# A change to a kernel

A Trainium2 kernel in raw Bass for eight cores. Each change is traced through the code before it is run; then its result is given, and at the end why.

## The inputs

From the reference program:

~~~python
kernel_name = 'mk_seq_preln_d1_jaxref_4096_63f434'
def setup_inputs(seed: int = 0):
    np.random.seed(seed)
    _w = jnp.asarray
    def _L0_attn_setup():
        import jax, jax.numpy as jnp
        import numpy as np
        HIDDEN = 4096
        NHQ = 32
        NHKV = 8
        HEAD_DIM = HIDDEN // NHQ
        THETA = 10000.0
        def _rope(x, theta_base):
            b, h, s, d = x.shape
            inv_freq = 1.0 / theta_base ** (jnp.arange(0, d, 2, dtype=jnp.float32)[:d // 2] / d)
            freqs = jnp.arange(s, dtype=jnp.float32)[:, None] * inv_freq[None, :]
            cos = jnp.cos(freqs).astype(x.dtype)
            sin = jnp.sin(freqs).astype(x.dtype)
            x1, x2 = (x[..., :d // 2], x[..., d // 2:])
            return jnp.concatenate([x1 * cos - x2 * sin, x2 * cos + x1 * sin], axis=-1)
        key = jax.random.key(seed)
        ks = jax.random.split(key, 5)
        std = 1.0 / np.sqrt(HIDDEN)
        x = jax.random.normal(ks[0], (2, 2048, HIDDEN), dtype=jnp.float32)
        Wq = jax.random.normal(ks[1], (HIDDEN, HIDDEN), dtype=jnp.float32) * std
        Wk = jax.random.normal(ks[2], (HIDDEN, NHKV * HEAD_DIM), dtype=jnp.float32) * std
        Wv = jax.random.normal(ks[3], (HIDDEN, NHKV * HEAD_DIM), dtype=jnp.float32) * std
        Wo = jax.random.normal(ks[4], (HIDDEN, HIDDEN), dtype=jnp.float32) * std
        return {'x': x, 'Wq': Wq, 'Wk': Wk, 'Wv': Wv, 'Wo': Wo}
    _L0_attn_in = _L0_attn_setup()
    def _L0_ffn_setup():
        import jax, jax.numpy as jnp
        import numpy as np
        LORA_R = 16
        SCALE = 16.0 / np.sqrt(16.0)
        NUM_EXPERTS = 4
        TOP_K = 2
        IN_F = 4096
        OUT_F = 4096
        key = jax.random.key(seed)
        k_x, k_a, k_b, k_r = jax.random.split(key, 4)
        x = jax.random.normal(k_x, (2, 2048, IN_F), dtype=jnp.float32)
        A = jax.random.normal(k_a, (NUM_EXPERTS, LORA_R, IN_F), dtype=jnp.float32) * (1.0 / np.sqrt(IN_F))
        B = jax.random.normal(k_b, (NUM_EXPERTS, OUT_F, LORA_R), dtype=jnp.float32) * 0.02
        Wr = jax.random.normal(k_r, (NUM_EXPERTS, IN_F), dtype=jnp.float32) * 0.02
        return {'x': x, 'A': A, 'B': B, 'Wr': Wr}
    _L0_ffn_in = _L0_ffn_setup()
    _d = {
        "L0_attn_x": _L0_attn_in["x"],
        "L0_attn_Wq": _L0_attn_in["Wq"],
        "L0_attn_Wk": _L0_attn_in["Wk"],
        "L0_attn_Wv": _L0_attn_in["Wv"],
        "L0_attn_Wo": _L0_attn_in["Wo"],
        "L0_ffn_A": _L0_ffn_in["A"],
        "L0_ffn_B": _L0_ffn_in["B"],
        "L0_ffn_Wr": _L0_ffn_in["Wr"],
    }
    _x0 = _d["L0_attn_x"]
    _d["L0_attn_x"] = jax.random.normal(jax.random.fold_in(jax.random.key(seed), 1), (8, 2048, 4096), dtype=_x0.dtype)
    del _x0
    return _d
~~~

## The kernel

This version passes the check below. Parts that the changes do not touch are left out, as marked.

~~~python
import numpy as np
import ml_dtypes
import concourse.bass as bass
import concourse.mybir as mybir
from concourse.bass_utils import run_bass_kernel_spmd
BFNP = ml_dtypes.bfloat16
F32 = mybir.dt.float32
F32R = mybir.dt.float32r
BF16 = mybir.dt.bfloat16
AX = mybir.AxisListType.X
OP = mybir.AluOpType
AF = mybir.ActivationFunctionType
NEG_SHIFT = -16.0
EPS = 1e-5
D = 4096
S = 2048
NCH = D // 128
NKV = 8
NG = 4
NT = S // 128
NE = 4
R = 16
ER = NE * R
EW = ER + NE + 1
SCL = float(1.0 / np.sqrt(128.0))
GQ = (1, 2, 3, 0)
TILES = tuple(4 * g + jl for g in range(NG) for jl in (3, 2, 1, 0))
STEPS = [(tp, j, i) for tp, j in enumerate(TILES) for i in range(j + 1)]
NSTEP = len(STEPS)
ENDS = [sum(j + 1 for j in TILES[:tp + 1]) - 1 for tp in range(NT)]
ONES_AT = {ENDS[tp] + 3: tp for tp in range(NT)}
OUT_AT = {ENDS[tp] + 5: tp for tp in range(NT)}
NTICK = NSTEP + 5
def stage_units(k):
    q = [(k, "Q", h, g) for h in range(4) for g in GQ]
    if k == 0:
        return [(k, c, 0, g) for g in range(NG) for c in "KV"] + q
    return q + [(k, c, 0, g) for c in "KV" for g in range(NG)]
UNITS = [u for k in range(NKV) for u in stage_units(k)]
NU = len(UNITS)
UNIT_NO = {u: n for n, u in enumerate(UNITS)}
ROPED = [u for u in UNITS if u[1] != "V"]
ROPE_NO = {u: n for n, u in enumerate(ROPED)}
HEADS = []
for u in UNITS:
    if u[:3] not in HEADS:
        HEADS.append(u[:3])
HEAD_NO = {hd: n for n, hd in enumerate(HEADS)}
FIRST_UNIT = {hd: min(n for n, u in enumerate(UNITS) if u[:3] == hd) for hd in HEADS}
FINAL_UNIT = {hd: max(n for n, u in enumerate(UNITS) if u[:3] == hd) for hd in HEADS}
NBLK = 4 * len(HEADS)
def ropes_ready(k, g):
    need = [(k, "K", 0, gg) for gg in range(g + 1)] + [(k, "Q", h, g) for h in range(4)]
    return max(ROPE_NO[u] for u in need) + 1
def adds_of(tp):
    return max(1, TILES[tp])
ADDS_THROUGH = [sum(adds_of(t) for t in range(tp + 1)) for tp in range(NT)]
ADDS_STAGE = ADDS_THROUGH[-1]
def adds_at(step):
    k, s = divmod(step, NSTEP)
    tp, j, i = STEPS[s]
    before = ADDS_THROUGH[tp] - adds_of(tp)
    return k * ADDS_STAGE + before + max(1, i)
def blk_slot(b):
    return b if b < 8 else (b - 8) % 7
def blk_fill(b):
    return sum(1 for x in range(b + 1) if blk_slot(x) == blk_slot(b))
def unit_ticks(n):
    k, pos = divmod(n, 24)
    if n < 24 or (n < NU and pos >= 16):
        return 0, 0, 0
    if n < NU:
        return k - 1, NTICK * pos // 16, NTICK * (pos + 1) // 16
    u = n - NU
    first = 0 if u == 0 else min(NTICK, 16 + 5 * (u - 1))
    return 7, first, min(NTICK, 16 + 5 * u)
def by_dve(n):
    return 2 + n % 2
def evacs_dve(n):
    return sum(by_dve(m) for m in range(n))
def evacs_act(n):
    return 4 * n - evacs_dve(n)
NH = 39
NW = 3
NOUT = 8
NPU = NG * 32
def deltas_in(u):
    g, j = divmod(u, 32)
    if g == 0 or j < 2 or j > 10:
        return range(0)
    a = 0 if j == 2 else 2 + 4 * (j - 3)
    return range((g - 1) * 32 + a, (g - 1) * 32 + min(32, 2 + 4 * (j - 2)))
def build_program():
    nc = bass.Bass("TRN2", target_bir_lowering=False)
    x_d = nc.dram_tensor("x", [S, D], F32, kind="ExternalInput").ap()
    xt_d = nc.dram_tensor("xt", [NG, 32, 128, 512], F32, kind="ExternalInput").ap()
    wqkv_d = nc.dram_tensor("wqkv", [NKV, 6, 128, D], F32, kind="ExternalInput").ap()
    wo_d = nc.dram_tensor("wo", [32, 128, D], F32, kind="ExternalInput").ap()
    awr_d = nc.dram_tensor("awr", [128, NCH * EW], F32, kind="ExternalInput").ap()
    bcat_d = nc.dram_tensor("bcat", [128, D // 2], F32, kind="ExternalInput").ap()
    cost_d = nc.dram_tensor("cost", [128, S], F32, kind="ExternalInput").ap()
    sint_d = nc.dram_tensor("sint", [128, S], F32, kind="ExternalInput").ap()
    iden_d = nc.dram_tensor("iden", [128, 128], BF16, kind="ExternalInput").ap()
    idenf_d = nc.dram_tensor("idenf", [EW, EW], F32, kind="ExternalInput").ap()
    tri_d = nc.dram_tensor("tri", [128, 128], BF16, kind="ExternalInput").ap()
    out_d = nc.dram_tensor("out", [NG, 32, 128, 512], F32, kind="ExternalOutput").ap()
    wos_d = nc.dram_tensor("wos", [32, 128, D], BF16, kind="Internal").ap()
    ao_d = nc.dram_tensor("aod", [NG, 128, 28 * 512], BF16, kind="Internal").ap()
    backing_h = nc.sbuf_tensor("backing", [128, 212800], mybir.dt.uint8).__enter__()
    base_addr = nc.lookup_mloc(backing_h).addr
    def at(name, cols, dtype, off):
        size = 2 if dtype == BF16 else 4
        assert off + cols * size <= 212800 and off % 4 == 0
        return nc.alloc_sbuf_tensor_at(name, [128, cols], dtype, offset=base_addr + off)
    XQ = 131072
    EO = XQ + 28672
    KO = EO + 4096
    TO = KO + 8192
    WR = TO + 16384
    ES = WR + 14336
    RC = ES + 4096
    TT = RC + 2048
    CO = TT + 2048
    xnT = at("xnT", NG * NCH * 512, BF16, 0)
    qslot = {(0, 0): at("q_0", 2048, BF16, XQ)}
    qslot[(1, 0)] = qslot[(0, 0)]
    for par in range(2):
        for g in range(1, NG):
            qslot[(par, g)] = at(f"q{par}_{g}", 2048, BF16, XQ + 4096 * (1 + 3 * par + g - 1))
    stage_off = [XQ, XQ + 16384, 3 * 32768, 3 * 32768 + 16384]
    xs = [at(f"xs{i}", D, F32, o) for i, o in enumerate(stage_off)]
    xsn = [at(f"xsn{i}", D if i < 3 else 2 * D, BF16, o) for i, o in enumerate(stage_off)]
    ering = [at(f"e{i}", 512, BF16, EO + 1024 * i) for i in range(4)]
    kt = at("kt", S, BF16, KO)
    vt = at("vt", S, BF16, KO + 4096)
    cost = at("cost_sb", S, F32, TO)
    sint = at("sint_sb", S, F32, TO + 8192)
    wblk = [at(f"wb{i}", 1024, BF16, WR + 2048 * i if i < 7 else ES) for i in range(8)]
    esum = [at(f"esum{i}", 512, F32R, ES + 2048 * i) for i in range(3)]
    esumf = [t[:, :].bitcast(F32) for t in esum]
    rcp = [at(f"rcp{i}", 512, F32, ES + 2048 * i) for i in range(3)]
    tb = [at(f"t{i}", 512, BF16, TT + 1024 * i) for i in range(2)]
    onesf = at("onesf", 128, F32, TT)
    iden = at("iden_sb", 128, BF16, CO)
    tri = at("tri_sb", 128, BF16, CO + 256)
    onesr = at("onesr", 128, F32R, CO + 512)
    onesb = at("onesb", 128, BF16, CO + 1024)
    bst = at("bst", 48, F32, CO + 1280)
# ... lines 149 to 157 left out
    h_off = ([28672, 30720] + [32768 + 2048 * i for i in range(16)]
             + [65536 + 8192 + 2048 * i for i in range(12)]
             + [3 * 32768 + 28672, 3 * 32768 + 30720] + [WR + 2048 * i for i in range(7)])
    h_free = ([UNIT_NO[(7, "V", 0, 0)]] * 2 + [UNIT_NO[(7, "V", 0, 1)]] * 16
              + [UNIT_NO[(7, "V", 0, 2)]] * 12 + [NU - 1] * 9)
    h = [at(f"h{i}", 512, F32, o) for i, o in enumerate(h_off)]
    wob = [at(f"wo{i}", D, BF16, o) for i, o in enumerate([TO, TO + 8192, 65536])]
    AQ = XQ + 4096
# ... lines 166 to 171 left out
    idenf = at("idenf_sb", EW, F32, AQ + 4416 + 7168 + 288)
    bcat = at("bcat_sb", D // 2, BF16, EO)
    midsb = at("midsb", 512, F32, KO)
    gcm = at("gcm", 272, F32, KO + 2048)
# ... lines 176 to 179 left out
    bank = [nc.psum_tensor(f"bank{i}", [128, 512], F32).__enter__()[:, :] for i in range(8)]
    pbank, sbank, obank = bank[0:2], bank[2:4], bank[4:6]
    nbank, mbank = bank[6], bank[7]
    def obank_no(t):
        return (4, 5, 7)[t % NT % 3] if t < 7 * NT else 4 + t % 2
    def obank_of(t):
        return bank[obank_no(t)]
    def obank_before(t):
        return max([x for x in range(max(0, t - NT), t) if obank_no(x) == obank_no(t)], default=-1)
    lnbank = [b.bitcast(BF16) for b in bank[2:6]]
    mbank_bf = mbank.bitcast(BF16)
    dbank = bank[2:6]
    def sem(name):
        return nc.semaphore(name).__enter__()
# ... lines 194 to 196 left out
    s_awr, s_bcat = sem("awr_in"), sem("bcat_in")
    s_x = [sem(f"x{i}_in") for i in range(4)]
    s_w = [sem(f"w{i}_in") for i in range(8)]
    s_conv = [sem(f"wo_kept{i}") for i in range(4)]
# ... lines 201 to 208 left out
    s_prj, s_blk = sem("unit_done"), sem("block_used")
    s_rr, s_rope = sem("rope_products"), sem("rope_done")
    s_vT, s_vtp, s_ve = sem("vT_evac"), sem("v_transposed"), sem("v_evac")
    s_sc, s_ex, s_tri_v, s_pv, s_es = (sem("scores_done"), sem("exp_done"), sem("tri_done"),
                                       sem("pv_done"), sem("rowsum_add"))
    s_n, s_ln, s_rcp, s_ao = sem("rowsum_bcast"), sem("rowsum_ln"), sem("rowsum_rcp"), sem("ao_done")
# ... lines 215 to 221 left out
    s_dl, s_la = sem("delta_mm"), sem("delta_add")
    def qhead(k, g, hh, p0=0, p1=128):
        return qslot[(k % 2, g)][p0:p1, hh * 512:(hh + 1) * 512]
    def qtile(k, g, jl):
        return qslot[(k % 2, g)][:, :].rearrange("p (h t) -> p h t", t=512)[
            :, :, jl * 128:(jl + 1) * 128]
    def heads4(ap):
        return ap.rearrange("p (h q) -> p h q", q=128)
    def xchunk(g, ci):
        if g == NG - 1:
            return xnT[:, g * NCH * 512:(g + 1) * NCH * 512].rearrange(
                "p (j c) -> p j c", j=4)[:, :, ci * 128:(ci + 1) * 128]
        return heads4(xnT[:, (g * NCH + ci) * 512:(g * NCH + ci + 1) * 512])
    def xnT_place(n, q):
        g, jl = divmod(n, 4)
        if g == NG - 1:
            c0 = g * NCH * 512 + jl * D + q * 1024
            return heads4(xnT[:, c0:c0 + 1024])
        return xnT[:, (g * NCH + q * 8) * 512:(g * NCH + q * 8 + 8) * 512].rearrange(
            "p (a t) -> p a t", t=512)[:, :, jl * 128:(jl + 1) * 128]
    def x_fill(n):
        return (n % 4, n // 4 + 1) if n < 12 else ((0, 4), (1, 4), (3, 4), (0, 5))[n - 12]
    def xs_half(n, half):
        if n == 14:
            return xsn[3][:, (4096 if half else 6144) + 0:(6144 if half else 8192)]
        return xsn[x_fill(n)[0]][:, half * 2048:(half + 1) * 2048]
    GATE_OPS = 18
    def tensor_program(e):
        def tile_transposes(n, q):
            src = xs_half(n, q // 2)
            e.wait_ge(s_xn, 2 * n + 2 if n == 14 else 2 * n + q // 2 + 1)
            if n and q < by_dve(n - 1):
                e.wait_ge(s_evd, evacs_dve(n - 1) + q + 1)
            elif n:
                e.wait_ge(s_eva, evacs_act(n - 1) + q - by_dve(n - 1) + 1)
            for c in range(8):
                m = nc.tensor.transpose(lnbank[q][:, c * 128:(c + 1) * 128],
                                        src[:, (q % 2 * 8 + c) * 128:(q % 2 * 8 + c + 1) * 128],
                                        iden[:, :])
            m.then_inc(s_tp, 1)
        def score(step):
            k, s = divmod(step, NSTEP)
            tp, j, i = STEPS[s]
            g, jl = divmod(j, 4)
            if tp % 4 == 0 and i == 0:
                e.wait_ge(s_rope, ropes_ready(k, g))
            if step >= 2:
                e.wait_ge(s_ex, step - 1)
            nc.tensor.matmul(heads4(sbank[step % 2]), kt[:, i * 128:(i + 1) * 128],
                             qtile(k, g, jl), start=True, stop=True).then_inc(s_sc, 1)
        def values(step):
            k, s = divmod(step, NSTEP)
            tp, j, i = STEPS[s]
            t = k * NT + tp
            if i == 0 and obank_before(t) >= 0:
                e.wait_ge(s_ao, obank_before(t) + 1)
            if i == 0 and tp == 2 and t < 7 * NT:
                e.wait_ge(s_ve, 4 * k + 4)
            if i == 0 and tp % 4 == 0:
                e.wait_ge(s_ve, k * 4 + j // 4 + 1)
            e.wait_ge(s_ex, step + 1)
            if i == j:
                e.wait_ge(s_tri_v, t + 1)
            nc.tensor.matmul(obank_of(t), vt[:, i * 128:(i + 1) * 128], ering[step % 4][:, :],
                             start=(i == 0), stop=(i == j)).then_inc(s_pv, 1)
        def row_sums(t):
            k, tp = divmod(t, NT)
            e.wait_ge(s_es, k * ADDS_STAGE + ADDS_THROUGH[tp])
            if t:
                e.wait_ge(s_ln, t)
            nc.tensor.matmul(nbank, onesr[:, :], esum[t % 3][:, :],
                             start=True, stop=True).then_inc(s_n, 1)
        def tick(k, s):
            if s < NSTEP:
                score(k * NSTEP + s)
            if s in ONES_AT:
                row_sums(k * NT + ONES_AT[s])
            if 2 <= s < NSTEP + 2:
                values(k * NSTEP + s - 2)
        def v_transposes(n):
            k, c, hh, g = UNITS[n]
            nv = k * 4 + g
            e.wait_ge(s_vT, nv + 1)
            if nv:
                e.wait_ge(s_ve, nv)
            if k and c == "V" and g == 0:
                e.wait_ge(s_ao, k * NT)
            for a in range(4):
                m = nc.tensor.transpose(mbank_bf[:, a * 128:(a + 1) * 128],
                                        tb[nv % 2][:, a * 128:(a + 1) * 128], iden[:, :])
            m.then_inc(s_vtp, 1)
        def tick_slots(n, span):
            k, a, b = unit_ticks(n)
            at_mm = {}
            for x in range(a, b):
                at_mm.setdefault((2 * (x - a) + 1) * span // (2 * (b - a)), []).append(x)
            return k, at_mm
        def bank_free(n):
            if n < 2:
                return
            u = UNITS[n - 2]
            if u[1] == "V":
                e.wait_ge(s_vT, u[0] * 4 + u[3] + 1)
            else:
                e.wait_ge(s_rr, 3 * (ROPE_NO[u] + 1))
        def delta_pair(d):
            g, j = divmod(d, 32)
# ... lines 329 to 334 left out
            block = slice((j // 2) * 128, (j // 2 + 1) * 128)
            nc.tensor.matmul(dbank[d % 4], bcat[0:64, block], gmidT[0:64, :],
                             start=True, stop=True).then_inc(s_dl, 1)
            nc.tensor.matmul(dbank[d % 4 + 1], bcat[64:128, block], gmidT[64:128, :],
                             start=True, stop=True).then_inc(s_dl, 1)
        def mid_product(u):
            g, j = divmod(u, 32)
            e.wait_ge(s_d, u + 1)
            if u == 0:
                e.wait_ge(s_awr, 16)
            nc.tensor.matmul(mbank[0:EW, :], awr[:, j * EW:(j + 1) * EW], dring[u % 3][:, :],
                             start=(j == 0), stop=(j == 31)).then_inc(s_mid, 1)
        def shift_product(g):
            e.wait_ge(s_hb, g + 1)
            if g == 0:
                e.wait_ge(s_ve, 4 * NKV)
            else:
                e.wait_ge(s_me, g)
            nc.tensor.matmul(mbank, onesb[:, :], dring[(g * 32) % 3][:, :],
                             start=True, stop=True).then_inc(s_shm, 1)
        def column_sums():
            e.wait_ge(s_ln, NKV * NT)
            for ci in range(NCH):
                m = nc.tensor.matmul(nbank[:, 0:EW], onesb[:, :], awr[:, ci * EW:(ci + 1) * EW],
                                     start=(ci == 0), stop=(ci == NCH - 1))
            m.then_inc(s_cs, 1)
        def token_stats(g):
# ... lines 362 to 368 left out
            for t in range(4):
                nc.tensor.transpose(nbank[:, t * EW:(t + 1) * EW],
                                    midsb[0:EW, t * 128:(t + 1) * 128], idenf[0:EW, 0:EW])
            for t in range(4):
                m = nc.tensor.matmul(nbank[:, 4 * EW + t:4 * EW + t + 1],
                                     ssq[:, t * 128:(t + 1) * 128], onec[:, 0:1],
                                     start=True, stop=True)
            m.then_inc(s_st, 1)
        def gmid_transposes(g):
            e.wait_ge(s_gv, GATE_OPS * (g + 1))
            if g == 0:
                e.wait_ge(s_ex, NKV * NSTEP)
            else:
                e.wait_ge(s_la, g * 32)
            for p0 in (0, 64):
                for t in range(4):
                    m = nc.tensor.matmul(dbank[3][p0:p0 + 64, t * 128:(t + 1) * 128],
                                         gmid[:, t * 64:(t + 1) * 64], iden[:, :],
                                         start=True, stop=True)
            m.then_inc(s_gt, 1)
# ... lines 389 to 392 left out
        for n, (k, c, hh, g) in enumerate(UNITS):
# ... lines 394 to 400 left out
            for ci in range(NCH):
# ... lines 402 to 407 left out
                if ci == NCH - 1:
                    m.then_inc(s_prj, 1)
                elif final and ci % 8 == 7:
                    m.then_inc(s_blk, 1)
                for s in at_mm.get(ci, ()):
                    tick(ka, s)
# ... lines 414 to 417 left out
        for u in range(NPU):
# ... lines 419 to 428 left out
            for ci in range(NCH):
                if j == 0 and ci == 28:
                    e.wait_ge(s_ao, 7 * NT + 4 * (g + 1))
                src = aoT[g % 2][:, ci * 512:(ci + 1) * 512] if ci < 28 else qhead(7, g, ci - 28)
                m = nc.tensor.matmul(pbank[u % 2], wob[u % NW][:, ci * 128:(ci + 1) * 128], src,
# ... lines 434 to 461 left out
    def scalar_program(e):
        def normalise(n, between):
            p = n % 2
            b = x_fill(n)[0]
            e.wait_ge(s_ag, n + 1)
            nc.scalar.activation(lnv[p], agg[p][:, 1:2], AF.Ln,
                                 bias=cvals[:, 0:1]).then_inc(s_ln1, 1)
            e.wait_ge(s_ln1, 2 * n + 1)
            nc.scalar.activation(rstd[p], lnv[p], AF.Exp,
                                 scale=cvals[:, 1:2]).then_inc(s_ln1, 1)
            e.wait_ge(s_ln1, 2 * n + 2)
# ... lines 473 to 482 left out
        def evac_xnT(n):
            for q in range(by_dve(n), 4):
                e.wait_ge(s_tp, 4 * n + q + 1)
                nc.scalar.activation(xnT_place(n, q), heads4(lnbank[q]), AF.Identity).then_inc(s_eva, 1)
        def evac_vT(n):
            k, c, hh, g = UNITS[n]
            nv = k * 4 + g
            e.wait_ge(s_prj, n + 1)
            if k == 0:
                e.wait_ge(s_rope, ROPE_NO[(0, "K", 0, g)] + 1)
            else:
                e.wait_ge(s_rope, ROPE_NO[(k, "K", 0, NG - 1)] + 1)
            if nv >= 2:
                e.wait_ge(s_vtp, nv - 1)
            nc.scalar.activation(tb[nv % 2][:, :], pbank[n % 2], AF.Identity).then_inc(s_vT, 1)
        def evac_v(n):
            k, c, hh, g = UNITS[n]
            nv = k * 4 + g
            e.wait_ge(s_vtp, nv + 1)
            if k:
                e.wait_ge(s_pv, k * NSTEP)
            nc.scalar.activation(vt[:, g * 512:(g + 1) * 512], mbank_bf[:, 0:512],
                                 AF.Identity).then_inc(s_ve, 1)
        def exponentials(step):
            e.wait_ge(s_sc, step + 1)
            if step >= 4:
                e.wait_ge(s_pv, step - 3)
                e.wait_ge(s_es, adds_at(step - 4))
            nc.scalar.activation(ering[step % 4][:, :], sbank[step % 2], AF.Exp,
                                 bias=cvals[:, 3:4], scale=cvals[:, 2:3]).then_inc(s_ex, 1)
        def inverse_sums(t):
            e.wait_ge(s_n, t + 1)
            nc.scalar.activation(rcp[t % 3][:, :], nbank, AF.Ln).then_inc(s_ln, 1)
            e.wait_ge(s_ln, t + 1)
            nc.scalar.activation(rcp[t % 3][:, :], rcp[t % 3][:, :], AF.Exp, scale=-1.0).then_inc(s_rcp, 1)
        def tick(k, s):
            if s < NSTEP:
                exponentials(k * NSTEP + s)
            if s in ONES_AT:
                inverse_sums(k * NT + ONES_AT[s])
        def square(u):
            g, j = divmod(u, 32)
            e.wait_ge(s_d, u + 1)
            if j == 0:
# ... lines 527 to 535 left out
        def evac_mid(g):
            e.wait_ge(s_mid, 32 * (g + 1))
            if g:
                e.wait_ge(s_st, g)
            nc.scalar.activation(midsb[0:EW, :], mbank[0:EW, :], AF.Identity).then_inc(s_me, 1)
        def gate_rows(g):
            e.wait_ge(s_gv, GATE_OPS * g + 4)
            nc.scalar.activation(gsm[:, 16:20], gsm[:, 12:16], AF.Ln,
                                 bias=cvals[:, 0:1]).then_inc(s_gr, 1)
            e.wait_ge(s_gr, 2 * g + 1)
            nc.scalar.activation(gsm[:, 20:24], gsm[:, 16:20], AF.Exp,
                                 scale=cvals[:, 1:2]).then_inc(s_gr, 1)
            e.wait_ge(s_gv, GATE_OPS * g + 13)
            nc.scalar.activation(gsm[:, 64:80], gsm[:, 48:64], AF.Exp).then_inc(s_gx, 1)
        def evac_gmidT(g):
            e.wait_ge(s_gt, g + 1)
            if g:
                e.wait_ge(s_dl, 32 * g)
            nc.scalar.activation(gmidT[:, :], dbank[3], AF.Identity).then_inc(s_gte, 1)
        e.wait_ge(s_cv, 8)
        nc.scalar.activation(small[:, 17:18], onec, AF.Ln)
        for n in range(NT):
            def between(n=n):
                if n:
                    evac_xnT(n - 1)
            normalise(n, between)
            if n in (8, 12):
                evac_vT(UNIT_NO[(0, "V", 0, (n - 8) // 4)])
            if n in (9, 13):
                evac_v(UNIT_NO[(0, "V", 0, (n - 9) // 4)])
        evac_xnT(NT - 1)
        evac_vT(UNIT_NO[(0, "V", 0, 2)])
        evac_v(UNIT_NO[(0, "V", 0, 2)])
        evac_vT(UNIT_NO[(0, "V", 0, 3)])
        for n in range(8, NU):
            k, a, b = unit_ticks(n)
            half = (a + b) // 2
            for s in range(a, half):
                tick(k, s)
            if UNITS[n - 1][1] == "V":
                evac_v(n - 1)
            for s in range(half, b):
                tick(k, s)
            if UNITS[n][1] == "V":
                evac_vT(n)
        for u in range(NPU):
# ... lines 582 to 604 left out
    def vector_program(e):
        def stats(n):
            p = n % 2
            b, fill = x_fill(n)
            if n:
                e.wait_ge(s_x[b], 16 * fill)
                e.wait_ge(s_ag, n)
            else:
                e.wait_ge(s_xh, 16)
            for su in range(8):
                if n == 0 and su == 4:
                    e.wait_ge(s_x[b], 16)
                nc.vector.bn_stats(bst[:, 6 * su:6 * (su + 1)],
                                   xs[b][:, 512 * su:512 * (su + 1)]).then_inc(s_bn, 1)
            e.wait_ge(s_bn, 8 * (n + 1))
            if n >= 2:
                e.wait_ge(s_rs, n - 1)
            nc.vector.bn_aggr(agg[p], bst[:, :]).then_inc(s_ag, 1)
            e.wait_ge(s_ag, n + 1)
            nc.vector.tensor_scalar(nmean[p], agg[p][:, 0:1], -1.0, 0.0,
                                    OP.mult, OP.add).then_inc(s_nm, 1)
        def evac_xnT(n, q):
            e.wait_ge(s_tp, 4 * n + q + 1)
            nc.vector.tensor_copy(xnT_place(n, q), heads4(lnbank[q])).then_inc(s_evd, 1)
        def rope(n):
            k, c, hh, g = UNITS[n]
            no = ROPE_NO[UNITS[n]]
            p = pbank[n % 2]
            c0 = g * 512
            e.wait_ge(s_prj, n + 1)
            if k == 0 and c == "K":
                e.wait_ge(s_cos[g], 16)
                e.wait_ge(s_sin[g], 16)
            if no:
                e.wait_ge(s_rope, no)
            if k == 0 and c == "K" and g:
                e.wait_ge(s_vtp, g)
            elif (k == 0 and hh == 0 and g == GQ[0]) or (k and c == "Q" and hh == 0 and g == GQ[0]):
                e.wait_ge(s_vtp, 4 * k if k else 4)
            nc.vector.tensor_tensor(tb[0][:, :], p, cost[:, c0:c0 + 512], OP.mult).then_inc(s_rr, 1)
            nc.vector.tensor_tensor(tb[1][0:64, :], p[64:128, :], sint[64:128, c0:c0 + 512],
                                    OP.mult).then_inc(s_rr, 1)
            nc.vector.tensor_tensor(tb[1][64:128, :], p[0:64, :], sint[0:64, c0:c0 + 512],
                                    OP.mult).then_inc(s_rr, 1)
            if c == "K":
                dst = kt[:, c0:c0 + 512]
                if k:
                    e.wait_ge(s_sc, k * NSTEP)
            else:
                dst = qhead(k, g, hh)
                if g == 0 and k:
                    e.wait_ge(s_aod[0], 16 * k)
                elif g and k >= 2:
                    e.wait_ge(s_aod[g], 16 * (k - 1))
            e.wait_ge(s_rr, 3 * (no + 1))
            nc.vector.tensor_tensor(dst, tb[0][:, :], tb[1][:, :], OP.add).then_inc(s_rope, 1)
        def accumulate(step):
            k, s = divmod(step, NSTEP)
            tp, j, i = STEPS[s]
            t = k * NT + tp
            er = ering[step % 4]
            e.wait_ge(s_ex, step + 1)
            if i == j:
                nc.vector.tensor_tensor(heads4(er[:, :]), heads4(er[:, :]),
                                        tri[:, :].unsqueeze(1).broadcast_to([128, 4, 128]),
                                        OP.mult).then_inc(s_tri_v, 1)
                e.wait_ge(s_tri_v, t + 1)
            if i == 0 and j:
                return
            if i <= 1 and t >= 3:
                e.wait_ge(s_ao, t - 2)
            if i == 0:
                nc.vector.tensor_copy(esum[t % 3][:, :], er[:, :]).then_inc(s_es, 1)
            elif i == 1:
                nc.vector.tensor_tensor(esum[t % 3][:, :], ering[(step - 1) % 4][:, :], er[:, :],
                                        OP.add).then_inc(s_es, 1)
            else:
                e.wait_ge(s_es, adds_at(step) - 1)
                nc.vector.tensor_tensor(esum[t % 3][:, :], esumf[t % 3], er[:, :],
                                        OP.add).then_inc(s_es, 1)
        def attention_out(t):
            k, tp = divmod(t, NT)
            g, jl = divmod(TILES[tp], 4)
            e.wait_ge(s_rcp, t + 1)
            e.wait_ge(s_pv, k * NSTEP + ENDS[tp] + 1)
            nc.vector.tensor_tensor(qtile(k, g, jl), heads4(obank_of(t)), heads4(rcp[t % 3][:, :]),
                                    OP.mult).then_inc(s_ao, 1)
        def tick(k, s):
            if s in OUT_AT:
                attention_out(k * NT + OUT_AT[s])
            if s < NSTEP:
                accumulate(k * NSTEP + s)
        def residual(u):
            hs = h[u % NH]
            e.wait_ge(s_xl[u % NOUT], 16 * (u // NOUT + 1))
            e.wait_ge(s_wo, u + 1)
            nc.vector.tensor_tensor(hs[:, :], pbank[u % 2], hs[:, :], OP.add).then_inc(s_h, 1)
        def cast_first(g):
            u = g * 32
            e.wait_ge(s_h, u + 1)
            if u >= 3:
                e.wait_ge(s_mid, u - 2)
                e.wait_ge(s_sq, u - 2)
            else:
                e.wait_ge(s_aod[1], 16 * 7)
                e.wait_ge(s_aod[2], 16 * 7)
                e.wait_ge(s_aod[3], 16 * 7)
            nc.vector.tensor_copy(dring[u % 3][:, :], h[u % NH][:, :]).then_inc(s_hb, 1)
        def shift_copy(g):
            e.wait_ge(s_shm, g + 1)
            nc.vector.tensor_copy(shift[:, :], mbank).then_inc(s_sh, 1)
            e.wait_ge(s_sh, g + 1)
        def centre(u):
            e.wait_ge(s_h, u + 1)
            if u >= 3:
                e.wait_ge(s_mid, u - 2)
                e.wait_ge(s_sq, u - 2)
            elif u:
                e.wait_ge(s_vtp, 4 * NKV)
            nc.vector.tensor_tensor(dring[u % 3][:, :], h[u % NH][:, :], shift[:, :],
                                    OP.subtract).then_inc(s_d, 1)
        def gates(g):
# ... lines 727 to 733 left out
            def row(c):
                return gsm[:, c:c + 4]
            def row3(c, shape):
                return row(c).unsqueeze(2).broadcast_to(shape)
            def grid(c):
                return gsm[:, c:c + 16].rearrange("p (t v) -> p t v", v=NE)
# ... lines 740 to 742 left out
            nc.vector.tensor_scalar(row(0).unsqueeze(2), mt[:, :, EW - 1:EW], 1.0 / D, 0.0,
                                    OP.mult, OP.add).then_inc(s_gv, 1)
            nc.vector.tensor_scalar(row(4), nbank[:, 4 * EW:4 * EW + 4], 1.0 / D, 0.0,
                                    OP.mult, OP.add).then_inc(s_gv, 1)
            e.wait_ge(s_gv, n0 + 2)
            nc.vector.tensor_tensor(row(8), row(0), row(0), OP.mult).then_inc(s_gv, 1)
            e.wait_ge(s_gv, n0 + 3)
            nc.vector.tensor_tensor(row(12), row(4), row(8), OP.subtract).then_inc(s_gv, 1)
            nc.vector.tensor_tensor(tm, csum[:, 0:EW - 1].unsqueeze(1).broadcast_to(sums),
                                    row3(0, sums), OP.mult).then_inc(s_gv, 1)
            e.wait_ge(s_gv, n0 + 5)
            nc.vector.tensor_tensor(cm, mt[:, :, 0:EW - 1], tm, OP.subtract).then_inc(s_gv, 1)
            e.wait_ge(s_gv, n0 + 6)
            e.wait_ge(s_gr, 2 * g + 2)
            nc.vector.tensor_tensor(cm, cm, row3(20, sums), OP.mult).then_inc(s_gv, 1)
            e.wait_ge(s_gv, n0 + 7)
            nc.vector.tensor_reduce(row(24), lg, AX, OP.max).then_inc(s_gv, 1)
# ... lines 760 to 762 left out
            nc.vector.scalar_tensor_tensor(grid(32), grid(32), -1e30, lg,
                                           OP.mult, OP.add).then_inc(s_gv, 1)
            e.wait_ge(s_gv, n0 + 10)
            nc.vector.tensor_reduce(row(28), grid(32), AX, OP.max).then_inc(s_gv, 1)
# ... lines 767 to 770 left out
            e.wait_ge(s_gx, g + 1)
            nc.vector.tensor_tensor(grid(96), grid(64), grid(80), OP.mult).then_inc(s_gv, 1)
            e.wait_ge(s_gv, n0 + 14)
            nc.vector.tensor_reduce(row(112), grid(96), AX, OP.add).then_inc(s_gv, 1)
# ... lines 775 to 777 left out
            nc.vector.scalar_tensor_tensor(grid(96), grid(96), 4.0, row3(116, four),
                                           OP.mult, OP.mult).then_inc(s_gv, 1)
            e.wait_ge(s_gv, n0 + 17)
            if g:
                e.wait_ge(s_gt, g)
            nc.vector.tensor_tensor(
                gmid[:, :].rearrange("p (t a r) -> p t a r", t=4, a=NE),
                cm[:, :, 0:ER].rearrange("p t (a r) -> p t a r", r=R),
                grid(96).unsqueeze(3).broadcast_to([128, 4, NE, R]), OP.mult).then_inc(s_gv, 1)
        def add_delta(d):
            hs = h[d % NH]
            e.wait_ge(s_dl, d + 1)
            nc.vector.tensor_tensor(hs[:, :], dbank[d % 4], hs[:, :], OP.add).then_inc(s_la, 1)
        nc.vector.memset(onesf[:, :], 1.0).then_inc(s_cv, 1)
        nc.vector.memset(onesb[:, :], 1.0 / 128.0).then_inc(s_cv, 1)
        nc.vector.memset(onec[:, :], 1.0).then_inc(s_cv, 1)
        nc.vector.memset(cvals[:, 0:1], EPS).then_inc(s_cv, 1)
        nc.vector.memset(cvals[:, 1:2], -0.5).then_inc(s_cv, 1)
        nc.vector.memset(cvals[:, 2:3], SCL).then_inc(s_cv, 1)
        nc.vector.memset(cvals[:, 3:4], NEG_SHIFT).then_inc(s_cv, 1)
        e.wait_ge(s_cv, 7)
        nc.vector.tensor_copy(onesr[:, :], onesf[:, :]).then_inc(s_cv, 1)
        e.wait_ge(s_cv, 8)
        for n in range(NT):
            stats(n)
            if n in (6, 10, 14):
                rope(UNIT_NO[(0, "K", 0, (n - 6) // 4)])
            if n:
                for q in range(by_dve(n - 1)):
                    evac_xnT(n - 1, q)
        for q in range(by_dve(NT - 1)):
            evac_xnT(NT - 1, q)
        rope(UNIT_NO[(0, "K", 0, 3)])
        e.wait_ge(s_tri, 16)
        for n in range(8, NU):
            k, a, b = unit_ticks(n)
            for s in range(a, b):
                tick(k, s)
            if UNITS[n][1] != "V":
                rope(n)
        for u in range(NPU):
            g, j = divmod(u, 32)
            k, a, b = unit_ticks(NU + u)
            for s in range(a, b):
                tick(k, s)
            for d in deltas_in(u):
                add_delta(d)
            if g and j == 1:
                gates(g - 1)
            if j == 1:
                shift_copy(g)
                centre(u - 1)
            residual(u)
            if j == 0:
# ... lines 832 to 834 left out
            if u == 31:
                e.wait_ge(s_cs, 1)
                nc.vector.tensor_scalar(csum[:, :], nbank[:, 0:EW], 128.0, 0.0,
                                        OP.mult, OP.add).then_inc(s_csd, 1)
        gates(NG - 1)
        for d in range(96, 128):
            add_delta(d)
    def sync_program(e):
        def load_x(n):
            b, fill = x_fill(n)
            if n >= 4:
                prev = max(m for m in range(n) if x_fill(m)[0] == b)
                e.wait_ge(s_tp, 4 * (prev + 1))
            if n == 0:
                e.dma_start(xs[0][:, 0:2048], x_d[0:128, 0:2048]).then_inc(s_xh, 16)
                e.dma_start(xs[0][:, 2048:4096], x_d[0:128, 2048:4096]).then_inc(s_x[0], 16)
                return
            e.dma_start(xs[b][:, :], x_d[n * 128:(n + 1) * 128, :]).then_inc(s_x[b], 16)
        def load_tables(g):
            cols = slice(g * 512, (g + 1) * 512)
            e.dma_start(cost[:, cols], cost_d[:, cols]).then_inc(s_cos[g], 16)
            e.dma_start(sint[:, cols], sint_d[:, cols]).then_inc(s_sin[g], 16)
        def load_wo(u):
            buf = u % NW
            if u == 0:
                e.wait_ge(s_rope, len(ROPED))
                for i in range(4):
                    e.wait_ge(s_conv[i], 16 * 32)
            elif u == 2:
                e.wait_ge(s_prj, UNIT_NO[(7, "V", 0, 2)] + 1)
            elif u >= NW:
                e.wait_ge(s_wo, u - NW + 1)
            e.dma_start(wob[buf][:, :], wos_d[u % 32:u % 32 + 1, :, :]).then_inc(s_wol[buf], 16)
        def load_ao(g):
            if g == 0:
                e.wait_ge(s_prj, UNIT_NO[(7, "V", 0, 0)] + 1)
            elif g == 1:
                e.wait_ge(s_prj, NU)
            else:
                e.wait_ge(s_wo, 32 * (g - 1))
            e.wait_ge(s_aod[g], 16 * 7)
            e.dma_start(aoT[g % 2][:, :], ao_d[g:g + 1, :, :]).then_inc(s_aol[g % 2], 16)
        def load_xt(u):
            g, j = divmod(u, 32)
            if u < NH:
                e.wait_ge(s_prj, h_free[u] + 1)
            else:
                e.wait_ge(s_out[(u - NH) % NOUT], 16 * ((u - NH) // NOUT + 1))
            if u >= NOUT:
                e.wait_ge(s_h, u - NOUT + 1)
            e.dma_start(h[u % NH][:, :], xt_d[g:g + 1, j:j + 1, :, :]).then_inc(s_xl[u % NOUT], 16)
        def store(d):
            g, j = divmod(d, 32)
            e.wait_ge(s_la, d + 1)
            if d >= NOUT:
                e.wait_ge(s_out[d % NOUT], 16 * (d // NOUT))
            e.dma_start(out_d[g:g + 1, j:j + 1, :, :], h[d % NH][:, :]).then_inc(s_out[d % NOUT], 16)
        load_x(0)
        e.dma_start(iden[:, :], iden_d[:, :]).then_inc(s_iden, 16)
        e.dma_start(tri[:, :], tri_d[:, :]).then_inc(s_tri, 16)
        for n in range(1, 4):
            load_x(n)
        for n in range(4, NT):
            load_x(n)
            if n % 4 == 0:
                load_tables(n // 4 - 1)
        load_tables(NG - 1)
        for k in range(7):
            for g in range(NG):
                e.wait_ge(s_ao, k * NT + 4 * (g + 1))
                e.dma_start(ao_d[g:g + 1, :, k * 2048:(k + 1) * 2048],
                            qslot[(k % 2, g)][:, :]).then_inc(s_aod[g], 16)
# ... lines 907 to 919 left out
            if j == 2 and g < 3:
                load_ao(g + 1)
            if u + 4 < NPU:
                load_xt(u + 4)
        for d in range(96, 128):
            store(d)
        for i in range(NOUT):
            e.wait_ge(s_out[i], 16 * (NPU // NOUT))
    def gpsimd_program(e):
        conv = 0
        for b in range(NBLK):
            hd, q = divmod(b, 4)
            k, c, hh = HEADS[hd]
            col = {"Q": hh, "K": 4, "V": 5}[c]
            if b >= 8:
                prev = b - 8 if b < 15 else b - 7
                phd, pq = divmod(prev, 4)
                if pq == 3:
                    e.wait_ge(s_prj, FINAL_UNIT[HEADS[phd]] + 1)
                else:
                    e.wait_ge(s_blk, 3 * phd + pq + 1)
            if b == 0:
                e.wait_ge(s_x[1], 16)
            e.dma_start(wblk[blk_slot(b)][:, :],
                        wqkv_d[k:k + 1, col:col + 1, :, q * 1024:(q + 1) * 1024]
                        ).then_inc(s_w[blk_slot(b)], 16)
            if b >= 32 and conv < 128:
                j, cq = divmod(conv, 4)
                if conv >= 4:
                    e.wait_ge(s_conv[conv % 4], 16 * (conv // 4))
                e.dma_start(wos_d[j:j + 1, :, cq * 1024:(cq + 1) * 1024],
                            wo_d[j:j + 1, :, cq * 1024:(cq + 1) * 1024]
                            ).then_inc(s_conv[conv % 4], 16)
                conv += 1
        for i in (1, 2, 3):
            e.wait_ge(s_aod[i], 16 * 7)
        e.dma_start(awr[:, :], awr_d[:, :]).then_inc(s_awr, 16)
        for u in range(NPU):
# ... lines 958 to 963 left out
            if u == 30:
                e.wait_ge(s_pv, NKV * NSTEP)
                e.wait_ge(s_es, NKV * ADDS_STAGE)
                e.dma_start(bcat[:, :], bcat_d[:, :]).then_inc(s_bcat, 16)
    with nc.Block() as block:
        @block.tensor
        def _(e):
            tensor_program(e)
        @block.scalar
        def _(e):
            scalar_program(e)
        @block.vector
        def _(e):
            vector_program(e)
        @block.sync
        def _(e):
            sync_program(e)
        @block.gpsimd
        def _(e):
            gpsimd_program(e)
    return nc
def make_tables():
# ... lines 986 to 990 left out
    sinv = np.sin(fr).astype(np.float32)
    cost = np.ascontiguousarray(np.concatenate([cosv.T, cosv.T], axis=0))
    sint = np.ascontiguousarray(np.concatenate([sinv.T, -sinv.T], axis=0))
    iden = np.eye(128, dtype=np.float32).astype(BFNP)
    idenf = np.eye(EW, dtype=np.float32)
    m = np.arange(128)[:, None]
    q = np.arange(128)[None, :]
    tri = (q >= m).astype(np.float32).astype(BFNP)
    return cost, sint, iden, idenf, tri
def column_blocks(w):
    n = w.shape[1] // 128
    return np.ascontiguousarray(
        w.reshape(NCH, 128, n, 128).transpose(2, 1, 0, 3).reshape(n, 128, D))
def make_inputs(wq, wk, wv, wo, A, B, Wr):
    cost, sint, iden, idenf, tri = make_tables()
    q = column_blocks(wq).reshape(NKV, 4, 128, D)
    kk = column_blocks(wk).reshape(NKV, 1, 128, D)
    vv = column_blocks(wv).reshape(NKV, 1, 128, D)
    wqkv = np.ascontiguousarray(np.concatenate([q, kk, vv], axis=1))
    a = np.concatenate([A.transpose(2, 0, 1).reshape(D, ER), Wr.T,
# ... lines 1011 to 1042 left out
~~~

## The check

Each version is built for the chip and then run in the instruction-level simulator with its race detector on. The run must end, and the outputs must be finite and agree with the reference within bounds. A version can fail by a data race, a semaphore race, a deadlock, NaN or inf, wrong values, a read of memory that it has not written, or a refusal by the build. The simulator fills memory that was never written with NaN and refuses most reads of bytes that still belong to an earlier tile. The race detector takes semaphore waits and drains, with what follows from them, as order. Queue order serves between TensorE's matmuls and transposes, except in the row-tile case below; on another engine it does not order a compute instruction's write after an earlier compute instruction's read, whatever the distance. It also counts as data races, when nothing orders them, two engines on one PSUM bank and 32-partition quadrant, reads included; two matmuls from different row tiles of one tiling mode into one bank and quadrant; and two Pool instructions in which different Q7 cores both read or both write the same 16 partitions, the cores being counted from each operand's start partition. A wait on an engine's compute instruction covers its earlier compute instructions. Most reads of SBUF or PSUM bytes last written under another tensor's name are refused, padding included.

## Change 1, to the kernel above

~~~diff
--- before.py
+++ after.py
@@ -29,8 +29,8 @@
 NSTEP = len(STEPS)
 ENDS = [sum(j + 1 for j in TILES[:tp + 1]) - 1 for tp in range(NT)]
 ONES_AT = {ENDS[tp] + 3: tp for tp in range(NT)}
-OUT_AT = {ENDS[tp] + 5: tp for tp in range(NT)}
-NTICK = NSTEP + 5
+OUT_AT = {ENDS[tp] + 6: tp for tp in range(NT)}
+NTICK = NSTEP + 6
 def stage_units(k):
     q = [(k, "Q", h, g) for h in range(4) for g in GQ]
     if k == 0:
@@ -62,7 +62,7 @@
     before = ADDS_THROUGH[tp] - adds_of(tp)
     return k * ADDS_STAGE + before + max(1, i)
 def blk_slot(b):
-    return b if b < 8 else (b - 8) % 7
+    return b if b < 8 else (b - 8) % 6
 def blk_fill(b):
     return sum(1 for x in range(b + 1) if blk_slot(x) == blk_slot(b))
 def unit_ticks(n):
@@ -130,7 +130,8 @@
     stage_off = [XQ, XQ + 16384, 3 * 32768, 3 * 32768 + 16384]
     xs = [at(f"xs{i}", D, F32, o) for i, o in enumerate(stage_off)]
     xsn = [at(f"xsn{i}", D if i < 3 else 2 * D, BF16, o) for i, o in enumerate(stage_off)]
-    ering = [at(f"e{i}", 512, BF16, EO + 1024 * i) for i in range(4)]
+    ering = [at(f"e{i}", 512, BF16, EO + 1024 * i if i < 4 else WR + 12288 + 1024 * (i - 4))
+             for i in range(6)]
     kt = at("kt", S, BF16, KO)
     vt = at("vt", S, BF16, KO + 4096)
     cost = at("cost_sb", S, F32, TO)
@@ -282,7 +283,7 @@
             e.wait_ge(s_ex, step + 1)
             if i == j:
                 e.wait_ge(s_tri_v, t + 1)
-            nc.tensor.matmul(obank_of(t), vt[:, i * 128:(i + 1) * 128], ering[step % 4][:, :],
+            nc.tensor.matmul(obank_of(t), vt[:, i * 128:(i + 1) * 128], ering[step % 6][:, :],
                              start=(i == 0), stop=(i == j)).then_inc(s_pv, 1)
         def row_sums(t):
             k, tp = divmod(t, NT)
@@ -296,8 +297,8 @@
                 score(k * NSTEP + s)
             if s in ONES_AT:
                 row_sums(k * NT + ONES_AT[s])
-            if 2 <= s < NSTEP + 2:
-                values(k * NSTEP + s - 2)
+            if 4 <= s < NSTEP + 4:
+                values(k * NSTEP + s - 4)
         def v_transposes(n):
             k, c, hh, g = UNITS[n]
             nv = k * 4 + g
@@ -505,10 +506,13 @@
                                  AF.Identity).then_inc(s_ve, 1)
         def exponentials(step):
             e.wait_ge(s_sc, step + 1)
-            if step >= 4:
-                e.wait_ge(s_pv, step - 3)
-                e.wait_ge(s_es, adds_at(step - 4))
-            nc.scalar.activation(ering[step % 4][:, :], sbank[step % 2], AF.Exp,
+            if step >= 6:
+                e.wait_ge(s_pv, step - 5)
+                e.wait_ge(s_es, adds_at(step - 6))
+            elif step == 4:
+                e.wait_ge(s_blk, 3)
+                e.wait_ge(s_prj, FINAL_UNIT[HEADS[1]] + 1)
+            nc.scalar.activation(ering[step % 6][:, :], sbank[step % 2], AF.Exp,
                                  bias=cvals[:, 3:4], scale=cvals[:, 2:3]).then_inc(s_ex, 1)
         def inverse_sums(t):
             e.wait_ge(s_n, t + 1)
@@ -662,7 +666,7 @@
             k, s = divmod(step, NSTEP)
             tp, j, i = STEPS[s]
             t = k * NT + tp
-            er = ering[step % 4]
+            er = ering[step % 6]
             e.wait_ge(s_ex, step + 1)
             if i == j:
                 nc.vector.tensor_tensor(heads4(er[:, :]), heads4(er[:, :]),
@@ -676,7 +680,7 @@
             if i == 0:
                 nc.vector.tensor_copy(esum[t % 3][:, :], er[:, :]).then_inc(s_es, 1)
             elif i == 1:
-                nc.vector.tensor_tensor(esum[t % 3][:, :], ering[(step - 1) % 4][:, :], er[:, :],
+                nc.vector.tensor_tensor(esum[t % 3][:, :], ering[(step - 1) % 6][:, :], er[:, :],
                                         OP.add).then_inc(s_es, 1)
             else:
                 e.wait_ge(s_es, adds_at(step) - 1)
@@ -878,6 +882,9 @@
             g, j = divmod(u, 32)
             if u < NH:
                 e.wait_ge(s_prj, h_free[u] + 1)
+                if u == NH - 1:
+                    e.wait_ge(s_pv, NKV * NSTEP)
+                    e.wait_ge(s_es, NKV * ADDS_STAGE)
             else:
                 e.wait_ge(s_out[(u - NH) % NOUT], 16 * ((u - NH) // NOUT + 1))
             if u >= NOUT:
@@ -932,7 +939,7 @@
             k, c, hh = HEADS[hd]
             col = {"Q": hh, "K": 4, "V": 5}[c]
             if b >= 8:
-                prev = b - 8 if b < 15 else b - 7
+                prev = b - 8 if b < 14 else b - 6
                 phd, pq = divmod(prev, 4)
                 if pq == 3:
                     e.wait_ge(s_prj, FINAL_UNIT[HEADS[phd]] + 1)
~~~

### Trace

1. Hunks in order.
 - `OUT_AT`: `ENDS[tp] + 5` becomes `+ 6`; `NTICK` 141 becomes 142 (`NSTEP` = 1+2+...+16 = 136). Touches `s_ao` timing and tick counts.
 - `blk_slot`: weight blocks from 8 on rotate over six slots instead of seven; `prev` in the gpsimd program follows (b − 6 from b = 14).
 - `ering`: six tiles; e4 and e5 at WR + 12288 and WR + 13312, the bytes of `wblk[6]` and `h[38]`.
 - `values`: slot `step % 6`, issued four ticks late instead of two.
 - `exponentials`: waits on `s_pv` step − 5 and `adds_at(step - 6)`; step 4 waits on `s_blk` and `s_prj`.
 - `accumulate`: ring indices modulo 6.
 - `load_xt`: u = 38 also waits on `s_pv` and `s_es`.

2. Weight slots. For b = 8..13 the slots are 0..5 and `prev` is 0..5. For b = 14 the slot is 0 and `prev` is 8, again slot 0; b = 15 has slot 1 and prev 9. Slot 6 is filled only by b = 6 and slot 7 only by b = 7. The user-side waits partly stand in left-out lines, but `blk_fill` counts through `blk_slot`, so it follows the new rotation. The gpsimd wait for `prev` matches the slot; this closes.

3. Can e4 overwrite `wblk[6]` while TensorE still reads it? Block 6 is head 1, part 2. For stage 0 the units alternate K and V, so `HEADS[1]` is V and its final unit is 7. Step 4 waits `e.wait_ge(s_prj, FINAL_UNIT[HEADS[1]] + 1)`, which is 8, the end of unit 7. Every matmul from block 6 is earlier on TensorE, and the DMA into it preceded those. Step 5 writes e5 later on ScalarE, behind the same wait. That line closes the hazard. The first reader of e4 waits on `s_ex`, so the bytes are written under the new name first.

4. The far end: `h[38]` lies at WR + 12288, over e4 and e5. `load_xt(38)` now waits for all `s_pv` and all `s_es`. The `tri` multiply precedes the counted add on VectorE, so it is covered. The other `h` slots at WR + 2048·i, i < 6, do not touch e4 or e5. Closed.

5. Ring reuse. `exponentials(step)` writes slot step % 6, last used by step − 6. `s_pv >= step - 5` means values of step − 6 are done; `s_es >= adds_at(step - 6)` covers that step's add. For step − 6 with i = 0, j > 0, `max(1, i)` demands the add of i = 1, which reads both ring slots. TensorE at tick 6 needs exp(4) only for score(6), and values(2) is issued at tick 6. Exp(6) needs values(0), issued at tick 4. No cycle here.

6. Output banks. In stages 0..6 tile t = 4 uses the bank of t = 1, and its first `values` is step 10 at tick 14; the output of t = 1 is planned for tick 12. In stage 7 two banks alternate: t = 4 (relative) waits for relative t = 2, planned at 8 + 6 = 14, and VectorE needs only exponentials up to 13 before it. Scores come before `values` in a tick, so the plan holds if VectorE reaches those ticks.

7. Does VectorE reach them? The delayed output has a second consumer: `accumulate` contains `if i <= 1 and t >= 3: e.wait_ge(s_ao, t - 2)`, because `esum` and `rcp` share three slots. The order in `vector_program`'s `tick` is `attention_out` if `s in OUT_AT`, then `accumulate`.
 `TILES` begins 3, 2, 1, 0, 7, so lengths are 4, 3, 2, 1, 8 and `ENDS` is 3, 6, 8, 9, 17. The new `OUT_AT` keys are 9, 12, 14, 15, 23 (formerly 8, 11, 13, 14, 22).
 - t = 3, step 9, i = 0, j = 0: no early return, since j is 0. It waits `s_ao >= 1`. `attention_out(0)` is at tick 9, ahead of `accumulate(9)` in the same tick. It holds, with no room.
 - t = 4, step 10, i = 0, j = 7: returns at `if i == 0 and j: return`, before the wait.
 - t = 4, step 11, i = 1: waits `s_ao >= 2`. The second increment is `attention_out(1)`, now at key 12. At tick 11 only `attention_out(0)` has been issued, so `s_ao` is 1.

8. Can anything else raise `s_ao`? The printed code increments it only in `attention_out`, `.then_inc(s_ao, 1)`, run only from VectorE's `tick`. The blocking wait sits on VectorE's own stream at tick 11, and the increment it needs comes after it in that stream at tick 12. The big-picture page of the Trainium skill gives each engine one instruction stream with its own program counter, so the later instruction cannot pass the wait. With `+ 5`, key 11 put `attention_out(1)` just ahead of that wait.

9. Is tick 11 surely reached in one unit, with no other order? In stage 0 the ticks are taken in sequence by `for s in range(a, b): tick(k, s)` for n ≥ 24: unit 24 carries 0..7 (142//16 = 8) and unit 25 carries 8..16, since 284//16 = 17. So ticks 11 and 12 lie in unit 25, in order. The `rope` of that unit comes after them.

10. What follows: `s_es` stays short of the add of step 11. Exp(16) asks for `adds_at(10)`, the count of that very add, so ScalarE stops; TensorE stops on `s_ex`; the DMA queues stop on `s_prj` or `s_ao`. The whole program stands still.

11. Remaining places. Phase two ends its ticks at u = 26 (16 + 130 ≥ 142), before the bcat load at u = 30. For u = 0 the output at tick 15 faces TensorE's wait at `ci == 28`; the span given to `tick_slots` there is left out, so no claim is made.

12. Weighing: the new ring's sharing with `wblk[6]` and `h[38]` is guarded by printed waits, and no earlier race appeared. The VectorE self-wait at stage 0, step 11 is certain on every schedule and comes first. The forecast is a deadlock: VectorE waits for `s_ao` of 2 that only its own next tick supplies.

Verdict before the run: it deadlocks (chance of passing: 2 in 100).

### Result

The version deadlocked.

~~~text
DeadlockException: Deadlock detected!
simulate(): machine quiescent with 5 timeline(s) still parked — deadlock:
  Core 0: DVE waits for an instruction of its own.
  Core 0: DVE is stuck at I-23776 (EventSemaphore, just before kernel.py:683): ao_done (Sem180) is 1 and must be >= 2. DVE I-23780 (TensorTensor, kernel.py:694) would add 1, but comes 4 instructions after this wait, on the same engine; 126 more instructions would add to it.
  Core 0: PL is stuck at I-31020 (EventSemaphore, just before kernel.py:950): block_used (Sem166) is 18 and must be >= 19. PE I-1880 (Matmult, kernel.py:406) would add 1, but comes 113 instructions after I-1767, where PE is stuck; 125 more instructions would add to it.
  Core 0: PE is stuck at I-1767 (EventSemaphore, just before kernel.py:286): ao_done (Sem180) is 1 and must be >= 2. DVE I-23780 (TensorTensor, kernel.py:694) would add 1, but comes 4 instructions after I-23776, where DVE is stuck; 126 more instructions would add to it.
  Core 0: SP is stuck at I-29874 (EventSemaphore, just before kernel.py:912): ao_done (Sem180) is 1 and must be >= 4. DVE I-23780 (TensorTensor, kernel.py:694) would add 1, but comes 4 instructions after I-23776, where DVE is stuck; 126 more instructions would add to it.
  Core 0: ACT is stuck at I-17839 (EventSemaphore, just before kernel.py:515): scores_done (Sem172) is 15 and must be >= 16. PE I-1775 (Matmult, kernel.py:271) would add 1, but comes 8 instructions after I-1767, where PE is stuck; 1072 more instructions would add to it.
~~~

## Trying a fix

Step 7 found it. The message's `ao_done` 1 against 2 on DVE is step 11's wait; I-23780, four instructions later, is `attention_out(1)` at key 12. The `+ 6` in `OUT_AT` is the fault. `+ 5` restores key 11; `esum` and `rcp` have no fourth slot.

~~~diff
--- before.py
+++ after.py
@@ -30,5 +30,5 @@
 ENDS = [sum(j + 1 for j in TILES[:tp + 1]) - 1 for tp in range(NT)]
 ONES_AT = {ENDS[tp] + 3: tp for tp in range(NT)}
-OUT_AT = {ENDS[tp] + 6: tp for tp in range(NT)}
+OUT_AT = {ENDS[tp] + 5: tp for tp in range(NT)}
 NTICK = NSTEP + 6
 def stage_units(k):
~~~

Output 1 now precedes step 11's wait. The last `values` of a tile is issued at `ENDS[tp] + 4`, so an output at `+ 5` needs only earlier ticks. Bank reuse holds too: in stage 7 tile 4 starts at tick 14 after output 2 at 13. `NTICK` 142 keeps a harmless empty tick. The remaining risk is the left-out span around `ci == 28` and a hidden race on the shared bytes; both look small. Chance of passing: 87 in 100.

The patched version passed the check.

The run confirms that key 11 removes the self-wait and that the six-slot ring and the later `values` pass this check together; it proves no hunk alone, and the patched version was not run on a chip. The patch cures the fault and gives up only the output's extra tick, for every tile. `NTICK = NSTEP + 6` could return to `+ 5`, which was not tried. That the span at `ci == 28` is a small risk rested on left-out lines.

## Why change 1 failed

A wait holds everything behind it in its own engine's order, so when the increment that it needs comes from the same engine, that increment has to be issued before it. That follows from the code (one program order on VectorE) and the Trainium skill's TensorE page, which calls DVE strict FIFO. Before the change, the output and the `esum` wait shared a tick in which `attention_out` comes first. A chip would therefore hang as well; not run.

The trace in hindsight. Steps 7 and 8 decided it and hold.

Step 10 is false in its downstream order. "Exp(16) asks for `adds_at(10)` ... so ScalarE stops": ACT is held one step earlier, needing `scores_done` 16 with 15 present. "TensorE stops on `s_ex`": PE waits for `ao_done` >= 2, likely the bank wait that step 6 placed at tick 14. "the DMA queues stop on `s_prj` or `s_ao`": Pool waits for `block_used` 19; only SP waits on `ao_done`.

Steps 2 and 11 leave points to omitted lines. The sharing argued in step 4 was not settled by the first result, since that run stopped in stage 0; the patched version keeps it unchanged and passed.

To carry over. When an output is moved a tick later in a software-pipelined schedule, check for every tile, the short ones first, whether a slot-reuse wait on the same engine (here `s_ao` before `esum`) is now issued ahead of the increment it needs.
